# A change to a kernel

A Trainium2 kernel in raw Bass. Each change is traced through the code before it is run; then its result is given, and at the end why.

## The inputs

From the reference program:

~~~python
kernel_name = 'mk_gnn_preln_d4_gnn_r16_2e2a41'
~~~

The reference program's inputs, by name, type and shape:

~~~text
x: float32 [625, 768]
src: int32 [10000]
dst: int32 [10000]
edge_type_3: int32 [10000]
node_type_3: int32 [625]
L0_gnn_W1: float32 [768, 2048]
L0_gnn_a1_src: float32 [4, 512]
L0_gnn_a1_dst: float32 [4, 512]
L0_gnn_b1: float32 [2048]
L0_gnn_W2: float32 [2048, 768]
L0_gnn_a2_src: float32 [1, 768]
L0_gnn_a2_dst: float32 [1, 768]
L0_gnn_b2: float32 [768]
L1_gnn_W1: float32 [768, 2048]
L1_gnn_att_src1: float32 [4, 512]
L1_gnn_att_dst1: float32 [4, 512]
L1_gnn_b1: float32 [2048]
L1_gnn_W2: float32 [2048, 768]
L1_gnn_att_src2: float32 [1, 768]
L1_gnn_att_dst2: float32 [1, 768]
L1_gnn_b2: float32 [768]
L2_gnn_node_emb: float32 [3, 128]
L2_gnn_w_rel1: float32 [3, 896, 896]
L2_gnn_w_root1: float32 [896, 896]
L2_gnn_b1: float32 [896]
L2_gnn_w_rel2: float32 [3, 896, 768]
L2_gnn_w_root2: float32 [896, 768]
L2_gnn_b2: float32 [768]
L2_gnn_w_rel3: float32 [3, 768, 768]
L2_gnn_w_root3: float32 [768, 768]
L2_gnn_b3: float32 [768]
L3_gnn_W1: float32 [768, 768]
L3_gnn_a_src1: float32 [8, 96]
L3_gnn_a_dst1: float32 [8, 96]
L3_gnn_b1: float32 [768]
L3_gnn_W2: float32 [768, 768]
L3_gnn_a_src2: float32 [1, 768]
L3_gnn_a_dst2: float32 [1, 768]
L3_gnn_b2: float32 [768]
~~~

## The kernel

This version passes the check below. Parts that the changes do not touch are left out, as marked.

~~~python
import numpy as np
import concourse.bass as bass
from concourse import mybir
from contextlib import ExitStack
F32, F32R, F16, BF16 = mybir.dt.float32, mybir.dt.float32r, mybir.dt.float16, mybir.dt.bfloat16
U16, I32 = mybir.dt.uint16, mybir.dt.int32
ALU, ACT, AX = mybir.AluOpType, mybir.ActivationFunctionType, mybir.AxisListType
N, D, E, R, TD = 625, 768, 10000, 3, 128
NT = 5
P = N // NT
NP = 628
HC = NP // 2
ET = E // P
EG = 1
NG = ET // EG
SLOTS = 7
MOST = -(-ET // SLOTS)
ETP = SLOTS * MOST
LOADED = 5
BACK = 3
KW = 125
NW = R * N // KW
NB = 18
SP2 = N + 1
DOTS = 2 * NT
BANK = 512
BANKS = 8
STAGED, SPLIT = 3 * 384, 5 * 384
LOADS = 4
WMAX = 384
SLOPE, EPS, ABSENT, FLOOR = 0.2, 1e-5, -1e37, -1e30
PASSES = ((0, 0), (0, 1), (1, 0))
EARLY_K = 4
FIRST_MATRIX = {1: ("project", 1, 0, 256), 2: ("relation", 1, 0, 0, 384), 3: ("project", 3, 0, 384)}
EXACT = 4096.0
CLONES = 2
GAT_HEADS = {0: (4, 512), 1: (4, 512), 3: (8, 96)}
RGCN_IN = {1: 7, 2: 7, 3: 6}
RGCN_CHUNKS = {1: ((0, 384), (384, 256), (640, 256)), 2: ((0, 384), (384, 384)), 3: ((0, 384), (384, 384))}
AGAIN_AFTER = {(0, 1): (0, 1), (0, 2): (2, 3), (1, 0): (4,)}
SCRATCH = 512
class Signals:
    def __init__(self, sems, known):
        self.sems, self.known, self.counts, self.seen = sems, known, dict.fromkeys(sems, 0), {}
    def up(self, name, *key, by=1):
        self.counts[name] += by
        self.seen[key] = (name, self.counts[name])
        return self.sems[name], by
    def same(self, key, *other):
        self.seen[other] = self.seen[key]
    def at(self, *key):
        name, value = self.known.get(key, (next(iter(self.sems)), 1))
        return self.sems[name], value
def groups(w):
    return ((0, 4, 256), (4, 1, 256)) if w <= 256 else ((0, 2, BANK), (2, 2, BANK), (4, 1, BANK))
def tick(l, h, t, lag=3):
    if t == 0:
        yield ("mask_rows", l, h, 0)
    if 0 <= t < NT:
        yield ("score_rows", l, h, t)
    if t + 1 < NT:
        yield ("mask_rows", l, h, t + 1)
    if 1 <= t <= NT:
        yield ("softmax", l, h, t - 1)
    if lag <= t < NT + lag:
        yield ("attention_T", l, h, t - lag)
def normalized(l, d):
    yield ("norm_T", l, d)
    yield ("norm_in", l, d)
def rows_of(s):
    yield ("rows", s)
    yield ("rows_lo", s)
    yield ("dots", s, 0, DOTS)
def wide_heads(l):
    heads = 4
    def chunk(h, i):
        return ("project", l, 2 * h + i, 256)
    def scored(h, d):
        yield ("mask_rows", l, h, d)
        yield ("score_rows", l, h, d)
        if d:
            yield ("softmax", l, h, d - 1)
    if l == 0:
        tiles = [(i, k) for i in range(2) for k in range(6)]
        def k_tile():
            i, k = tiles.pop(0)
            yield ("part", chunk(0, i), k, k + 1)
            yield ("split", chunk(0, i), k + 1)
            if k == 5:
                yield ("rows", chunk(0, i))
# ... lines 91 to 204 left out
def gat_steps(l):
# ... lines 206 to 231 left out
            if t >= 3:
                yield ("attention_T", l, (t - 3) // NT, (t - 3) % NT)
            if d == 2 and h + 1 < heads:
                yield ("spread", l, h + 1)
            if h and d == 4:
                yield ("aggregate", l, h - 1, 0)
            if h > 1 and d == 0:
                yield ("aggregate_rest", l, h - 2, 0)
            if h > 1 and d == 1:
                yield ("elu", l, h - 2, 0)
        h = heads - 1
        yield from (("aggregate", l, h, 0), ("aggregate_rest", l, h, 0), ("elu", l, h, 0), ("elu_sum", l, h, 0), ("elu_high", l, h, 0))
    else:
        yield from wide_heads(l)
    h = heads
    for c in range(3):
        yield ("project2", l, c, 256)
        yield from rows_of(("project2", l, c, 256))
    yield from (("score_sum", l, h), ("spread", l, h), ("scores", l, h))
    for t in range(NT + 2):
        yield from tick(l, h, t, 2)
        if l == 1 and t == 1:
            yield ("split_to", FIRST_MATRIX[2], STAGED // WMAX)
        if t >= 4:
            yield ("output", l, t - 4)
            if t > 4 and l != 3:
                yield from normalized(l + 1, t - 5)
    if l == 3:
        yield ("output", l, 3)
        yield ("output", l, 4)
        return
    if l == 1:
        yield ("pick_rows",)
    yield ("output", l, 3)
# ... lines 266 to 340 left out
    def begin(s, tiles):
        if s in FIRST_MATRIX.values():
            out["early", s] = tiles[:EARLY_K]
    for l, (heads, dh) in GAT_HEADS.items():
        w1, w2 = I[f"W1_{l}"], I[f"W2_{l}"]
        rows = 128 if l < 3 else 96
# ... lines 347 to 375 left out
def build(nc, I, out, known):
    ctx = ExitStack()
    with ctx:
        STEPS = list(steps())
        tiles_of, _ = weight_tiles(I)
        first_tile, W, begun, wend = {}, [], {}, {}
# ... lines 382 to 390 left out
        def ring(columns):
            wide = next(first_tile[s] for s in STEPS if s[0] == "relation")
            at_col, before = [], []
            for n in range(len(W)):
                size = 256 if n < wide else WMAX
                i = (n if n < wide else n - wide) % (columns // size)
                at_col.append(i * size)
                over = [m for m in range(max(0, n - 16), n)
                        if at_col[m] < i * size + size and i * size < at_col[m] + (256 if m < wide else WMAX)]
                before.append(over[-1] if over else None)
            return at_col, before
        stage_col, stage_before = ring(STAGED)
        pair_col, pair_before = ring(SPLIT)
        def staged(n):
            _, rows, w = W[n]
            return stage[:rows, stage_col[n]:stage_col[n] + w]
        def pair(n, part, w=None):
            _, rows, width = W[n]
            return pairs[:rows, part, pair_col[n]:pair_col[n] + (w or width)]
# ... lines 410 to 441 left out
        sems = {n: ctx.enter_context(nc.semaphore(n)) for n in names + dmas}
        G = Signals(sems, known)
        up, at = G.up, G.at
        base = -(-nc.sbuf_base // 32) * 32
        def sb(name, shape, dt, off):
            off = -(-off // 32) * 32
            return nc.alloc_sbuf_tensor_at(name, shape, dt, offset=base + off)
        tile_b = 2 * NP * 4
        XB = sb("XB", [128, 7, 2, NP], F32R, 0)
        o1 = 7 * tile_b
        XA = sb("XA", [128, 9, 2, NP], F32R, o1)
        og = o1 + 9 * tile_b
        def sg(name, shape, dt, size):
            nonlocal og
            t = sb(name, shape, dt, og)
            og += -(-size // 32) * 32
            return t
        Hg = sg("Hg", [P, NT, 2, 1024], F32R, NT * 2 * 1024 * 4)
        AT = sg("AT", [P, NT, 2, NP], F32R, NT * 2 * NP * 4)
# ... lines 461 to 469 left out
        asp = sg("asp", [P, 2, 8, NT], F32, 2 * 8 * NT * 4)
        asq = sg("asq", [P, 2, NT], F32, 2 * NT * 4)
# ... lines 472 to 481 left out
        MT = sb("MT", [128, R, NT, NP], F32R, ol); ol += R * NT * NP * 4
# ... lines 483 to 486 left out
        def sl(name, shape, dt, size):
            nonlocal ol
            t = sb(name, shape, dt, ol)
            ol += -(-size // 32) * 32
            return t
# ... lines 492 to 498 left out
        def sc(name, shape, dt, size):
            nonlocal oc
            t = sb(name, shape, dt, oc)
            oc += -(-size // 32) * 32
            return t
        CW = R * N + 1
# ... lines 505 to 545 left out
        def sa(name, shape, dt, size):
            nonlocal oa
            t = sb(name, shape, dt, oa)
            oa += -(-size // 32) * 32
            return t
# ... lines 551 to 587 left out
        x_scr = nc.dram_tensor("x_scratch", [3, N, D], F32).ap()
        cr_scr = nc.dram_tensor("relation_counts", [N * R, N], U16).ap()
        deg_scr = nc.dram_tensor("relation_degrees", [N * R], F32).ap()
        cn_scr = nc.dram_tensor("edge_counts", [N, NP], U16).ap()
        ps = ctx.enter_context(nc.psum_tensor("ps", [128, BANKS * BANK], F32))
        fill_of, place, user = {}, [], {}
        def slot(q):
            s0 = place[q] * BANK
            return ps[:, s0:min(s0 + 2 * BANK, BANKS * BANK)]
        def halves(q, rows, n=HC):
            return slot(q).rearrange("p (c n) -> p c n", c=2)[:rows, :, :n]
        def pitched(q):
            return slot(q)[:P, :NT * 128].rearrange("p (j c) -> p j c", j=NT)[:, :, :P]
        def h2(ap):
            return ap.rearrange("p (c n) -> p c n", c=2)
        def source(s):
            if s[0] == "project":
                return [(XB, k, 128) for k in range(6)]
            if s[0] == "project2":
                if s[1] == 3:
                    return [(XA, k, 96) for k in range(8)]
                return [(XA, k, 128) if k < 9 else (XB, k - 9, 128) for k in range(16)]
            return [((XB if s[1] == 2 else XA), k, 128) for k in range(RGCN_IN[s[1]])]
        def source_ready(s, k):
            if s[0] == "project":
                return ("input lo", s[1], NT - 1)
            if s[0] == "project2":
                return ("x2 lo", s[1], k) if s[1] == 3 else ("x2 lo", s[1], k // 4, k % 4)
            if s[1] == 1:
                return ("embed lo",) if k == 6 else ("input lo", 2, NT - 1)
            c = next(c for c, (f0, w) in enumerate(RGCN_CHUNKS[s[1] - 1]) if f0 <= 128 * k < f0 + w)
            return ("stage lo", s[1] - 1, c, k - RGCN_CHUNKS[s[1] - 1][c][0] // 128)
        def row_dest(s, s0, n, part, w):
            if s[0] == "project":
                c0 = s[2] * w % 1024
                return Hg[:, s0:s0 + n, part, c0:c0 + w]
            if s[0] == "project2":
                return Hg[:, s0:s0 + n, part, s[2] * w:s[2] * w + w]
            return Hl[:rows_in(s, s0), s0:s0 + n, s[3], part, :w]
        def copied(s):
            return s[0] == "project" and s[-1] == 256
        def psum_rows(q, n, pitch, w, rows=P):
            return slot(q)[:rows, :n * pitch].rearrange("p (n c) -> p n c", n=n)[:, :, :w]
        def rows_in(s, t):
            return P + CLONES if s[0] == "relation" and t == NT - 1 else P
        def att_of(l, h):
            return XB if l == 3 and h % 2 else AT
        gat_projects = [s[1] for s in STEPS if s[0] == "rows" and s[1][0] in ("project", "project2")]
        narrow_projects = [s for s in gat_projects if s[0] == "project" and s[-1] == 256]
        def pieces(s):
            if s[0] == "project" and s[1] == 3:
                return [(4 * s[2] + i, 96 * i, 96) for i in range(4)]
            return [(s[2] if s[0] == "project2" else s[2] % 2, 0, s[3])]
        def last_piece(s):
            _, l, h = s
            heads = GAT_HEADS[l][0]
            if h == heads:
                return ("project2", l, 2, 256)
            return ("project", l, 2 * h + 1, 256) if l < 3 else ("project", l, h // 4, 384)
# ... lines 647 to 661 left out
        def agg_key(l, h, f):
            return (l, h, f) if l < 3 else (l, h)
        def x2_place(l, h, f):
            if l == 3:
                return XA, h
            i = 4 * h + f
            return (XA, i) if i < 9 else (XB, i - 9)
        block = ctx.enter_context(nc.Block())
        @block.tensor
        def _(pe):
# ... lines 672 to 674 left out
            def acquire(*key, banks=2):
# ... lines 676 to 683 left out
                for last_user in sorted({user[b] for b in mine if b in user}):
                    pe.wait_ge(*at("free", last_user))
                for b in mine:
                    user[b] = q
                return q
            pe.wait_ge(*at("ident",))
            for s in STEPS:
                kind = s[0]
                if kind in ("project", "project2", "relation", "part", "early", "late"):
                    k_from, k_to = ((0, EARLY_K) if kind in ("early", "late") else
                                    s[2:] if kind == "part" else (begun.get(s, 0), None))
                    if kind in ("part", "early", "late"):
                        s = s[1]
                    w = s[-1]
                    src = source(s)
                    gs = groups(w)
                    mine = range(len(gs) - 1) if kind == "early" else (
                        range(len(gs) - 1, len(gs)) if kind == "late" else range(len(gs)))
                    qs = ([fill_of["rows", s, g] for g in range(len(gs))] if k_from else
                          [fill_of["rows", s, g] for g in range(len(gs) - 1)] if kind == "late" else [])
                    waited = None
                    for k0 in range(k_from, k_to or len(src), 2):
                        block_k = range(k0, min(k0 + 2, k_to or len(src)))
                        for g in mine:
                            s0, ns, pitch = gs[g]
                            if k0 == 0:
                                qs.append(acquire("rows", s, g, banks=-(-ns * pitch // BANK)))
                                if kind in ("part", "early", "late"):
                                    held.update(range(place[qs[g]], place[qs[g]] - (-ns * pitch // BANK)))
                            for k in block_k:
                                X, xi, rows = src[k]
                                n = first_tile[s] + k
                                if g == len(gs) - 1 and k == 0 and s[:2] == ("relation", 1):
                                    pe.wait_ge(*at("clones in"))
                                if g == mine[0]:
                                    ready = source_ready(s, k)
                                    if kind == "early":
                                        ready = (*ready[:2], NT - 2)
                                    if ready != waited:
                                        waited = ready
                                        pe.wait_ge(*at(*waited))
                                    pe.wait_ge(*at("weights lo", n))
                                for t in range(ns):
                                    m = rows_in(s, s0 + t)
                                    o = slot(qs[g])[:m, t * pitch:t * pitch + w]
                                    for i, (a, b) in enumerate(PASSES):
                                        last = mm(o, X[:rows, xi, a, P * (s0 + t):P * (s0 + t) + m],
                                                  pair(n, b),
                                                  start=k == 0 and i == 0 and t * pitch % BANK == 0,
                                                  stop=k == len(src) - 1 and i == 2, skip_group_check=True)
                                if g == len(gs) - 1 and k < block_k[-1]:
                                    last.then_inc(*up("weights_used", "weights used", n))
                            if block_k[-1] == len(src) - 1:
                                last.then_inc(*up("psum_filled", "filled", "rows", s, g))
                        if block_k[-1] == len(src) - 1:
                            G.same(("filled", "rows", s, len(gs) - 1), "weights used", n)
                        elif kind != "early":
                            last.then_inc(*up("weights_used", "weights used", n))
                elif kind == "rows" and s[1][0] != "combine_rows":
                    for g, (s0, ns, pitch) in enumerate(groups(s[1][-1])):
                        first_bank = place[fill_of["rows", s[1], g]]
                        held.difference_update(range(first_bank, first_bank - (-ns * pitch // BANK)))
                elif kind == "spread":
                    q = acquire(*s)
                    pe.wait_ge(*at("scores col", *s[1:]))
                    hb = heads_order[s[1:]] % 2
                    for j in range(NT):
                        last = nc.tensor.transpose(slot(q)[:P, 128 * j:128 * j + P],
                                                   asad[:, hb, 0, j:j + 1].to_broadcast([P, P]), ident[:P, :P])
                    last.then_inc(*up("psum_filled", "filled", *s))
                elif kind in ("attention_T", "mean_T"):
                    M = prob if kind == "attention_T" else mean
                    d = s[-1]
                    q = acquire(*s)
                    pe.wait_ge(*at("rows ready", *s))
                    for j in range(NT):
                        m = P + CLONES if kind == "mean_T" and j == NT - 1 else P
                        last = nc.tensor.transpose(slot(q)[:m, 128 * j:128 * j + P], M[:, d, P * j:P * j + m],
                                                   ident[:P, :P])
                    last.then_inc(*up("psum_filled", "filled", *s))
                elif kind == "degrees":
                    q = acquire(*s)
                    pe.wait_ge(*at("inverse degrees"))
                    for j in range(NT):
                        last = nc.tensor.transpose(slot(q)[:, 128 * j:128 * j + P],
                                                   inv[:, j, s[1]:s[1] + 1].to_broadcast([P, 128]), ident[:P, :P])
                    last.then_inc(*up("psum_filled", "filled", *s))
                elif kind == "repeats":
                    q = acquire(*s)
                    pe.wait_ge(*at("ones"))
                    for d in range(NT):
                        pe.wait_ge(*at("repeats in", d))
                        for c in range(2):
                            last = mm(halves(q, 128)[:, c, :], ones16[:, :], repeats[:, d, HC * c:HC * c + HC],
                                      start=d == 0, stop=d == NT - 1)
                    last.then_inc(*up("psum_filled", "filled", *s))
                elif kind in ("aggregate", "aggregate_rest"):
                    _, l, h, f = s
# ... lines 782 to 786 left out
                    for c in ((0, 1) if l < 3 else (0,) if first_half else (1,)):
                        if f == 0:
                            pe.wait_ge(*at("att lo", l, h, 2 + 2 * c))
                        for t in range(NT):
                            for i, (a, b) in enumerate(PASSES):
# ... lines 792 to 794 left out
                    if l < 3 or not first_half:
                        last.then_inc(*up("psum_filled", "filled", *key))
                elif kind == "output":
                    _, l, d = s
                    q = acquire(*s)
                    pe.wait_ge(*at("att lo", l, GAT_HEADS[l][0], d))
                    for c in range(2):
                        for t in range(NT):
# ... lines 803 to 806 left out
                        if c == 0 and (l, d) == (3, NT - 1):
                            last.then_inc(*up("psum_filled", "filled first half", *s))
                    last.then_inc(*up("psum_filled", "filled", *s))
                elif kind == "norm_T":
                    q = acquire(*s)
                    pe.wait_ge(*at("norm rows", *s[1:]))
                    rows = hn if s[1] else h_first[:, s[2]]
                    for k in range(6):
                        c0 = k * P if k < 3 else BANK + (k - 3) * P
                        last = nc.tensor.transpose(slot(q)[:, c0:c0 + P], rows[:, 128 * k:128 * k + 128], ident[:P, :P])
                    if s[1] == 2:
                        pe.wait_ge(*at("picks"))
                        for k in range(6):
                            c0 = 3 * P + 1 + CLONES * k
                            last = mm(slot(q)[:, c0:c0 + CLONES], rows[:, 128 * k:128 * k + 128],
                                      pickc[:, s[2], :], start=True, stop=True, skip_group_check=True)
                    last.then_inc(*up("psum_filled", "filled", *s))
                elif kind == "bounds":
                    q = acquire(*s, banks=6)
                    pe.wait_ge(*at("touched"))
                    for side in range(2):
                        for w in range(NB):
                            c0 = (place[q] + 3 * side + w // 6) * BANK + NG * (w % 6)
                            last = nc.tensor.transpose(ps[:1, c0:c0 + NG], touch[:, 1 + side, w:w + 1],
                                                       ident[:NG, :NG])
                    last.then_inc(*up("psum_filled", "filled", *s))
                elif kind == "count" and s[1] < 0:
                    pe.wait_ge(*at("bounds"))
                    _, passes = nc.values_load_multi_w_load_instructions(
                        bounds[0:1, 0, :NW + 1], engines=[mybir.EngineType.PE], min_val=0, max_val=NW * MOST)
                elif kind == "degree_T":
                    q = acquire(*s)
                    pe.wait_ge(*at("relation counts", NW - 1))
                    nc.tensor.transpose(slot(q)[:NW, :KW], deg[:, :], ident[:P, :P]).then_inc(
                        *up("psum_filled", "filled", *s))
                elif kind == "count":
# ... lines 843 to 944 left out
                        last.then_inc(*up("psum_filled", "filled", "combine_tile", c, d, r))
# ... lines 946 to 950 left out
            def load_weights(upto):
                while loaded[0] < min(upto, len(W)):
                    n = loaded[0]
                    ap = W[n][0]
                    if stage_before[n] is not None:
                        sp.wait_ge(*at("weights lo", stage_before[n]))
                    sp.dma_start(staged(n), ap).then_inc(
                        *up(f"weight_in{n % LOADS}", "weights in", n, by=16))
                    loaded[0] += 1
# ... lines 960 to 1006 left out
        def _(pool):
            split = [0]
            def split_lo(upto):
                while split[0] < min(upto, len(W)):
                    n = split[0]
                    pool.wait_ge(*at("weights hi", n))
                    nc.gpsimd.tensor_tensor(pair(n, 1), staged(n), pair(n, 0).bitcast(F32), ALU.subtract).then_inc(
                        *up("weights_lo", "weights lo", n))
                    split[0] += 1
# ... lines 1016 to 1043 left out
            def log_mask(again, d, whole, b):
                pool.wait_ge(*at("log counts", again, d))
                nc.gpsimd.tensor_tensor(lnc[:, d, :N], lnc[:, d, :N], whole[:, b, :N], ALU.add).then_inc(
                    *up("log_mask", "mask", again, d))
            for s in STEPS:
# ... lines 1049 to 1061 left out
                elif kind == "graph":
                    d = s[1]
                    pool.wait_ge(*at("edge counts", d))
                    nc.gpsimd.tensor_scalar(lnc[:, d, :N], cn[:, d % 2, :N], 0.0, ABSENT, ALU.is_equal,
                                            ALU.mult).then_inc(*up("pool_step", "absent", False, d))
                    pool.wait_ge(*at("absent", False, d))
                    pool.wait_ge(*at("self loops", d))
                    nc.gpsimd.tensor_scalar(lnc[:, d, P * d:P * d + P], diag[:, d % 2, :], 0.0, ABSENT, ALU.is_equal,
# ... lines 1070 to 1083 left out
        def _(act):
            A = nc.scalar.activation
            split = [0]
            def split_hi(upto):
                while split[0] < min(upto, len(W)):
                    n = split[0]
                    act.wait_ge(*at("weights in", n))
                    if pair_before[n] is not None:
                        act.wait_ge(*at("weights used", pair_before[n]))
                    A(pair(n, 0), staged(n), ACT.Copy).then_inc(
                        *up("weights_hi", "weights hi", n))
                    split[0] += 1
            def load_x(i):
# ... lines 1097 to 1108 left out
                if kept:
                    act.wait_ge(*at("x stored", i - 5))
                act.dma_start(xl[:, i % 2, c0:c0 + w], src[P * d:P * d + P, c0:c0 + w]).then_inc(
                    *up(f"x_in{i % 2}", "x in", i, by=16))
            def load_vectors(i):
                s = gat_projects[i]
                if i >= 2:
                    act.wait_ge(*at("vectors read", i - 2))
                w = s[3]
                for v, name in enumerate(("a1", "a2")[s[0] == "project2"] + x for x in ("src", "dst")):
                    src = I[f"{name}_{s[1]}"][s[2] * w:s[2] * w + w]
                    act.dma_start(ab[:, i % 2, v, :w], src.partition_broadcast(P)).then_inc(
                        *up(f"att_vec{i % 2}", "vectors in", i, v, by=16))
            def store_x(i, ap, dst):
                act.dma_start(dst, ap).then_inc(*up(f"x_out{i % 2}", "x stored", i, by=16))
            def norm_rows(n, x_ap):
                b = n % 2
                act.wait_ge(*at("norm shift", n))
                l, d = norm_list[n]
                if l:
                    act.wait_ge(*at("filled", "norm_T", *norm_list[n - 1]))
                A(hn[:, :] if l else h_first[:, d], x_ap, ACT.Relu, bias=nb[:, b, :], scale=rstd[:, b, :]).then_inc(
                    *up("norm_rows", "norm rows", *norm_list[n]))
            def row_hi(s, w):
                for g, (s0, ns, pitch) in enumerate(groups(w)):
                    act.wait_ge(*at("filled", "rows", s, g))
                    q = fill_of["rows", s, g]
                    A(row_dest(s, s0, ns, 0, w), psum_rows(q, ns, pitch, w, rows_in(s, s0)), ACT.Copy).then_inc(
                        *up("hi_ready", "rows hi", s, g))
                    if copied(s):
                        i = narrow_projects.index(s)
                        if i and g == 0:
                            act.wait_ge(*at("full read", i - 1))
                        if s[1] and s[2] == g == 0:
                            act.wait_ge(*at("x and bias", xr["output", s[1] - 1, NT - 1]))
                        A(full[:, s0:s0 + ns, :], psum_rows(q, ns, pitch, w), ACT.Copy).then_inc(
                            *up("hi_ready", "rows full", s, g))
                        G.same(("rows full", s, g), "free", q)
            def log_self(d):
                b, wb = d % 2, 1 - d % 2
                act.wait_ge(*at("edge counts", d))
                if d >= 2:
                    act.wait_ge(*at("mask", False, d - 2))
                A(cw[:, wb, :N], cn[:, b, :N], ACT.Ln, bias=tiny[:, :]).then_inc(
                    *up("log_counts", "log edges", d))
                act.wait_ge(*at("self loops", d))
                act.wait_ge(*at("log edges", d))
                A(cw[:, wb, P * d:P * d + P], diag[:, b, :], ACT.Ln, bias=tiny[:, :]).then_inc(
                    *up("log_counts", "log counts", False, d))
            def log_counts(again, d, whole):
                act.wait_ge(*at("at least one", again, d))
                A(whole[:, d % 2, :N], whole[:, d % 2, :N], ACT.Ln).then_inc(
                    *up("log_counts", "log counts", again, d))
            def transposed_hi(s, dest, name):
                d = s[-1]
                act.wait_ge(*at("filled", *s))
                A(dest[:P, 0:NT, 0, P * d:P * d + P], pitched(fill_of[s]), ACT.Copy).then_inc(
                    *up("att_hi", name + " hi", *s[1:]))
# ... lines 1167 to 1170 left out
            for s in STEPS:
# ... lines 1172 to 1179 left out
                elif kind == "count" and s[1] >= 0:
# ... lines 1181 to 1185 left out
                    A(cr[:, w % 2, :].rearrange("p (c n) -> p c n", c=2), halves(q, P, SP2 // 2), ACT.Copy,
                      accum_out=deg[:, w:w + 1]).then_inc(*up("count_rows", "relation counts", w))
                    G.same(("relation counts", w), "free", q)
                elif kind == "graph":
                    log_self(s[1])
                elif kind == "norm_in":
                    l, d = s[1:]
                    q = fill_of["norm_T", l, d]
                    X = XA if l == 2 else XB
# ... lines 1195 to 1211 left out
                elif kind == "scores":
                    l, h = s[1:]
                    n = heads_order[s[1:]]
                    act.wait_ge(*at("filled", "spread", l, h))
                    if n:
                        prev = soft_order[(*list(heads_order)[n - 1], NT - 1)]
                        act.wait_ge(*at("leaky rows", prev))
                    for i, scale in enumerate((1.0, SLOPE)):
                        A(asb[:, i, :N].rearrange("p (j c) -> p j c", j=NT), pitched(fill_of["spread", l, h]), ACT.Copy,
                          scale=scale).then_inc(*up("score_rows", "scores", n, i))
                    G.same(("scores", n, 1), "score rows", l, h)
                    G.same(("scores", n, 1), "free", fill_of["spread", l, h])
# ... lines 1224 to 1367 left out
        def _(dve):
            V = nc.vector
            last_tile = None
            junks, picks_done = [0], [0]
            def stats(n, x_ap):
                b = n % 2
                if n >= 2:
                    dve.wait_ge(*at("norm scale", n - 2))
                for i in range(2):
                    V.bn_stats(bns[:, b, i, :], x_ap[:, 384 * i:384 * i + 384]).then_inc(
                        *up("dve_step", "half stats", n, i))
                dve.wait_ge(*at("half stats", n, 1))
                V.bn_aggr(mv[:, b, :], bns[:, b, :, :].rearrange("p a c -> p (a c)")).then_inc(
                    *up("norm_stats", "norm stats", n))
            bound_steps = iter(range(50))
            def step(instruction):
                key = ("bounds step", next(bound_steps))
                instruction.then_inc(*up("bounds_step", *key))
                dve.wait_ge(*at(*key))
            def minus_hi(out_ap, whole, hi_ap):
                return V.tensor_tensor(out_ap, whole, hi_ap.bitcast(F32), ALU.subtract)
            def finish_tile():
                nonlocal last_tile
                if last_tile is not None:
                    X, xi, m, b, hi, lo = last_tile
                    dve.wait_ge(*at(*hi))
                    if lo[0] == "stage lo":
                        V.scalar_tensor_tensor(out=X[:, xi, 1, :], in0=rl[:, b, :], scalar=0.0,
                                               in1=X[:, xi, 0, :].bitcast(F32), op0=ALU.max,
                                               op1=ALU.subtract).then_inc(*up("x2_lo", *lo))
                    else:
                        minus_hi(X[:m, xi, 1, :], rl[:m, b, :], X[:m, xi, 0, :]).then_inc(*up("x2_lo", *lo))
                last_tile = None
            def transposed_lo(s, dest, name):
                d = s[-1]
                dve.wait_ge(*at(name + " hi", *s[1:]))
                c = slice(P * d, P * d + P)
                minus_hi(dest[:P, 0:NT, 1, c], pitched(fill_of[s]), dest[:P, 0:NT, 0, c]).then_inc(
                    *up("att_lo", name + " lo", *s[1:]))
                G.same((name + " lo", *s[1:]), "free", fill_of[s])
            def sum_relations(d):
# ... lines 1409 to 1413 left out
                T = V.tensor_tensor
# ... lines 1415 to 1425 left out
            def pick_columns(out_of, rows, n, picked=picked):
                for j in range(CLONES):
                    k = picks_done[0]
                    picks_done[0] += 1
                    if k >= 2:
                        dve.wait_ge(*at("pick", k - 2))
                    V.tensor_tensor_reduce(out=picked[:n, k % 2, :N], in0=rows, in1=pick[:n, j, :N], scale=1.0,
                                           scalar=0.0, op0=ALU.mult, op1=ALU.add, accum_out=out_of(j)).then_inc(
                        *up("stage_step", "pick", k))
                return "pick", picks_done[0] - 1
# ... lines 1436 to 1460 left out
            def score_pads(again):
                V.memset(asb[:, :, N:NP], 0.0).then_inc(*up("graph", "score pad", again))
                V.memset(lnc[:, :, N:NP], FLOOR).then_inc(*up("graph", "mask pad", again))
                dve.wait_ge(*at("mask pad", again))
            def mask_again(d):
                if d == 0:
                    dve.wait_ge(*at("stage lo", 2, 1, 2))
                    score_pads(True)
                    dve.wait_ge(*at("graph in"))
                counts = cg_four[:, d, :N] if d < NT - 1 else cg_last[:, :N]
                V.tensor_scalar(lnc[:, d, :N], counts, 0.0, ABSENT, ALU.is_equal, ALU.mult).then_inc(
                    *up("graph", "absent", True, d))
                if d >= 2:
                    dve.wait_ge(*at("mask", True, d - 2))
                V.tensor_scalar(cw_again[:, d % 2, :N], counts, 1.0, None, ALU.max).then_inc(
                    *up("graph", "at least one", True, d))
# ... lines 1477 to 1482 left out
            for s in STEPS:
# ... lines 1484 to 1491 left out
                elif kind == "norm_in":
                    l, d = s[1:]
                    q = fill_of["norm_T", l, d]
                    X = XA if l == 2 else XB
# ... lines 1496 to 1602 left out
                elif kind == "degree_T":
                    dve.wait_ge(*at("filled", *s))
                    V.tensor_copy(deg_T[:, :], slot(fill_of[s])[:NW, :KW]).then_inc(
                        *up("count_step", "degree columns"))
                    G.same(("degree columns",), "free", fill_of[s])
# ... lines 1608 to 1617 left out
                elif kind == "repeats":
                    n = iter(range(20))
                    def note(instruction):
                        key = ("repeat", next(n))
                        instruction.then_inc(*up("repeat_step", *key))
                        dve.wait_ge(*at(*key))
# ... lines 1624 to 1626 left out
                    dve.wait_ge(*at("filled", *s))
                    V.tensor_scalar(h2(marked[:, :]), halves(fill_of[s], 128), 1.0, None, ALU.min).then_inc(
                        *up("repeat_step", "marked"))
                    G.same(("marked",), "free", fill_of[s])
# ... lines 1631 to 1642 left out
                elif kind == "rows_lo":
                    s = s[1]
                    kind = s[0]
                    w = s[-1]
                    if kind == "relation" and s[1:3] == (1, 0) and s[3]:
                        count_columns(s[3])
                    for g, (s0, ns, pitch) in enumerate(groups(w)):
                        q = fill_of["rows", s, g]
                        rows = psum_rows(q, ns, pitch, w, rows_in(s, s0))
                        if copied(s):
                            dve.wait_ge(*at("rows full", s, g))
                            rows = full[:, s0:s0 + ns, :]
                        else:
                            dve.wait_ge(*at("rows hi", s, g))
                        last = minus_hi(row_dest(s, s0, ns, 1, w), rows, row_dest(s, s0, ns, 0, w))
                        last.then_inc(*up("lo_ready", "rows lo", s, g))
                        if kind == "relation":
                            G.same(("rows lo", s, g), "free", q)
                elif kind == "dots":
                    s, first_dot, last_dot = s[1:]
                    w = s[-1]
                    i = gat_projects.index(s)
                    if first_dot == 0:
                        dve.wait_ge(*at("vectors in", i, 1))
                    for g, (s0, ns, pitch) in enumerate(groups(w)):
                        q = fill_of["rows", s, g]
                        rows = full[:, s0:s0 + ns, :] if copied(s) else psum_rows(q, ns, pitch, w)
                        for t in range(ns):
                            for part, c0, pw in pieces(s):
                                for v in range(2):
                                    if not first_dot <= 2 * (s0 + t) + v < last_dot:
                                        continue
                                    j = junks[0]
                                    junks[0] += 1
                                    if j >= 2:
                                        dve.wait_ge(*at("dot", j - 2))
                                    V.tensor_tensor_reduce(
                                        out=junk[:, j % 2, :pw], in0=rows[:, t, c0:c0 + pw],
                                        in1=ab[:, i % 2, v, c0:c0 + pw], scale=1.0, scalar=0.0, op0=ALU.mult,
                                        op1=ALU.add, accum_out=asp[:, v, part, s0 + t:s0 + t + 1]).then_inc(
                                        *up("rows_used", "dot", j))
                        if copied(s):
                            G.same(("dot", junks[0] - 1), "full read", narrow_projects.index(s))
                        else:
                            G.same(("dot", junks[0] - 1), "free", q)
                    if last_dot == DOTS:
                        G.same(("dot", junks[0] - 1), "vectors read", i)
                        G.same(("dot", junks[0] - 1), "dots", s)
                elif kind == "score_sum":
                    l, h = s[1:]
                    n = heads_order[s[1:]]
                    hb = n % 2
                    heads = GAT_HEADS[l][0]
                    dve.wait_ge(*at("dots", last_piece(s)))
                    if n >= 2:
                        dve.wait_ge(*at("filled", "spread", *list(heads_order)[n - 2]))
                    if h == heads:
                        V.tensor_tensor(asq[:, :, :], asp[:, :, 0, :], asp[:, :, 1, :], ALU.add).then_inc(
                            *up("scores_step", "two parts", l))
                        dve.wait_ge(*at("two parts", l))
                        V.tensor_tensor(asad[:, hb, :, :], asq[:, :, :], asp[:, :, 2, :], ALU.add).then_inc(
                            *up("scores_step", "scores col", l, h))
                    elif l < 3:
                        V.tensor_tensor(asad[:, hb, :, :], asp[:, :, 0, :], asp[:, :, 1, :], ALU.add).then_inc(
                            *up("scores_step", "scores col", l, h))
                    else:
                        V.tensor_copy(asad[:, hb, :, :], asp[:, :, h, :]).then_inc(
                            *up("scores_step", "scores col", l, h))
                    dve.wait_ge(*at("scores col", l, h))
                    if n >= 2:
                        prev = list(heads_order)[n - 2]
                        dve.wait_ge(*at("leaky rows", soft_order[(*prev, NT - 1)]))
                    V.tensor_scalar(ad8[:, hb, :], asad[:, hb, 1, :], 1 - SLOPE, None, ALU.mult).then_inc(
                        *up("scores_step", "target scores", l, h))
                elif kind == "mask_rows":
                    l, h, d = s[1:]
                    n = soft_order[s[1:]]
                    dve.wait_ge(*at("score rows", l, h))
                    dve.wait_ge(*at("target scores", l, h))
                    if n >= NT:
                        dve.wait_ge(*at("filled", "attention_T", *list(soft_order)[n - NT]))
# ... lines 1724 to 1742 left out
                elif kind == "elu":
# ... lines 1744 to 1748 left out
                    dve.wait_ge(*at("elu exp", n))
                    V.tensor_scalar(mn[:m, n % 2, :], mn[:m, n % 2, :], 1.0, -1.0, ALU.min, ALU.add).then_inc(
                        *up("elu_step", "elu min", n))
                elif kind == "elu_sum":
# ... lines 1753 to 1757 left out
                    dve.wait_ge(*at("b1 in", l))
                    dve.wait_ge(*at("elu min", n))
                    V.scalar_tensor_tensor(out=h2(rl[:m, n % 2, :]), in0=halves(q, m), scalar=b1t[:m, bcol:bcol + 1],
                                           in1=h2(mn[:m, n % 2, :]), op0=ALU.add, op1=ALU.max).then_inc(
# ... lines 1762 to 1804 left out
                elif kind == "embed_operands":
                    dve.wait_ge(*at("emb in"))
                    V.tensor_copy(ntf[:, :], nti[:, :]).then_inc(*up("embed", "types float"))
                    V.memset(nth[:, N:NP].bitcast(F32), 0.0).then_inc(*up("embed", "types pad"))
                    dve.wait_ge(*at("relation ids"))
                    V.tensor_copy(rid[:, :], rii[:, :]).then_inc(*up("embed", "ids float"))
                    V.tensor_copy(emh[:, 0, :], emf[:, :]).then_inc(*up("embed", "emb hi"))
# ... lines 1812 to 1877 left out
                        dve.wait_ge(*at("filled", "combine_tile", c, d, r))
# ... lines 1879 to 1897 left out
                    dve.wait_ge(*at("filled", "combine_tile", 1, NT - 1, R - 1))
# ... lines 1899 to 1901 left out
def describe(nc, inputs):
    arrays = {}
    for name, a in inputs.items():
        arrays[name] = nc.dram_tensor(f"in_{name}", a.shape, mybir.dt.from_np(a.dtype), kind="ExternalInput").ap()
    return arrays, nc.dram_tensor("out_x", (N, D), F32, kind="ExternalOutput").ap()
# ... lines 1907 to 1916 left out
        rows = 128 if l < 3 else 96
# ... lines 1918 to 1927 left out
def kernel(**inputs):
    import concourse.bacc as bacc
    from concourse.bass_utils import run_bass_kernel_spmd
    arrays = laid_out({n: np.asarray(a) for n, a in inputs.items()})
    known = {}
    for _ in range(2):
        nc = bacc.Bacc("TRN2", target_bir_lowering=False, num_devices=1, dynamic_dma_scratch_size=SCRATCH)
        I, out = describe(nc, arrays)
        known = build(nc, I, out, known)
    r = run_bass_kernel_spmd(nc, [{f"in_{n}": a for n, a in arrays.items()}], core_ids=[0])
    return r.results[0]["out_x"]
~~~

## The check

Each version is built for the chip and then run in the instruction-level simulator with its race detector on. The run must end, and the outputs must be finite and agree with the reference within bounds. A version can fail by a data race, a semaphore race, a deadlock, NaN or inf, wrong values, a read of memory that it has not written, or a refusal by the build. The simulator fills memory that was never written with NaN and refuses most reads of bytes that still belong to an earlier tile.

## Change 1, to the kernel above

~~~diff
--- before.py
+++ after.py
@@ -34,6 +34,7 @@
 FIRST_MATRIX = {1: ("project", 1, 0, 256), 2: ("relation", 1, 0, 0, 384), 3: ("project", 3, 0, 384)}
 EXACT = 4096.0
 CLONES = 2
+BY_ROWS = 4
 GAT_HEADS = {0: (4, 512), 1: (4, 512), 3: (8, 96)}
 RGCN_IN = {1: 7, 2: 7, 3: 6}
 RGCN_CHUNKS = {1: ((0, 384), (384, 256), (640, 256)), 2: ((0, 384), (384, 384)), 3: ((0, 384), (384, 384))}
@@ -244,10 +245,12 @@
     else:
         yield from wide_heads(l)
     h = heads
-    for c in range(3):
+    for c in range(2):
         yield ("project2", l, c, 256)
         yield from rows_of(("project2", l, c, 256))
-    yield from (("score_sum", l, h), ("spread", l, h), ("scores", l, h))
+    last = ("project2", l, 2, 256)
+    yield from (("part_sum", l), last, ("rows", last), ("dots", last, 0, DOTS), ("score_sum", l, h), ("rows_lo", last))
+    yield from (("spread", l, h), ("scores", l, h))
     for t in range(NT + 2):
         yield from tick(l, h, t, 2)
         if l == 1 and t == 1:
@@ -702,6 +705,8 @@
                     qs = ([fill_of["rows", s, g] for g in range(len(gs))] if k_from else
                           [fill_of["rows", s, g] for g in range(len(gs) - 1)] if kind == "late" else [])
                     waited = None
+                    by_rows = s[0] == "project2" and s[2] == 2
+                    k_to = len(src) - BY_ROWS if by_rows else k_to
                     for k0 in range(k_from, k_to or len(src), 2):
                         block_k = range(k0, min(k0 + 2, k_to or len(src)))
                         for g in mine:
@@ -739,6 +744,25 @@
                             G.same(("filled", "rows", s, len(gs) - 1), "weights used", n)
                         elif kind != "early":
                             last.then_inc(*up("weights_used", "weights used", n))
+                    if by_rows:
+                        block_k = range(len(src) - BY_ROWS, len(src))
+                        for g, (s0, ns, pitch) in enumerate(gs):
+                            for t in range(ns):
+                                for k in block_k:
+                                    X, xi, rows = src[k]
+                                    n = first_tile[s] + k
+                                    if s0 + t == 0:
+                                        pe.wait_ge(*at(*source_ready(s, k)))
+                                        pe.wait_ge(*at("weights lo", n))
+                                    for i, (a, b) in enumerate(PASSES):
+                                        last = mm(slot(qs[g])[:P, t * pitch:t * pitch + w],
+                                                  X[:rows, xi, a, P * (s0 + t):P * (s0 + t) + P], pair(n, b),
+                                                  start=False, stop=k == block_k[-1] and i == 2, skip_group_check=True)
+                                    if s0 + t == NT - 1 and k < block_k[-1]:
+                                        last.then_inc(*up("weights_used", "weights used", n))
+                                last.then_inc(*up("psum_filled", "row filled", s, s0 + t))
+                            G.same(("row filled", s, s0 + ns - 1), "filled", "rows", s, g)
+                        G.same(("row filled", s, NT - 1), "weights used", n)
                 elif kind == "rows" and s[1][0] != "combine_rows":
                     for g, (s0, ns, pitch) in enumerate(groups(s[1][-1])):
                         first_bank = place[fill_of["rows", s[1], g]]
@@ -1132,6 +1156,8 @@
             def row_hi(s, w):
                 for g, (s0, ns, pitch) in enumerate(groups(w)):
                     act.wait_ge(*at("filled", "rows", s, g))
+                    if s[0] == "project2" and s[2] == 2:
+                        act.wait_ge(*at("dots", s))
                     q = fill_of["rows", s, g]
                     A(row_dest(s, s0, ns, 0, w), psum_rows(q, ns, pitch, w, rows_in(s, s0)), ACT.Copy).then_inc(
                         *up("hi_ready", "rows hi", s, g))
@@ -1656,7 +1682,7 @@
                             dve.wait_ge(*at("rows hi", s, g))
                         last = minus_hi(row_dest(s, s0, ns, 1, w), rows, row_dest(s, s0, ns, 0, w))
                         last.then_inc(*up("lo_ready", "rows lo", s, g))
-                        if kind == "relation":
+                        if kind == "relation" or s[:1] == ("project2",) and s[2] == 2:
                             G.same(("rows lo", s, g), "free", q)
                 elif kind == "dots":
                     s, first_dot, last_dot = s[1:]
@@ -1668,6 +1694,8 @@
                         q = fill_of["rows", s, g]
                         rows = full[:, s0:s0 + ns, :] if copied(s) else psum_rows(q, ns, pitch, w)
                         for t in range(ns):
+                            if s[0] == "project2" and s[2] == 2:
+                                dve.wait_ge(*at("row filled", s, min(s0 + t | 1, NT - 1)))
                             for part, c0, pw in pieces(s):
                                 for v in range(2):
                                     if not first_dot <= 2 * (s0 + t) + v < last_dot:
@@ -1683,11 +1711,16 @@
                                         *up("rows_used", "dot", j))
                         if copied(s):
                             G.same(("dot", junks[0] - 1), "full read", narrow_projects.index(s))
-                        else:
+                        elif s[0] != "project2" or s[2] < 2:
                             G.same(("dot", junks[0] - 1), "free", q)
                     if last_dot == DOTS:
                         G.same(("dot", junks[0] - 1), "vectors read", i)
                         G.same(("dot", junks[0] - 1), "dots", s)
+                elif kind == "part_sum":
+                    l = s[1]
+                    dve.wait_ge(*at("dots", ("project2", l, 1, 256)))
+                    V.tensor_tensor(asq[:, :, :], asp[:, :, 0, :], asp[:, :, 1, :], ALU.add).then_inc(
+                        *up("scores_step", "two parts", l))
                 elif kind == "score_sum":
                     l, h = s[1:]
                     n = heads_order[s[1:]]
@@ -1697,8 +1730,6 @@
                     if n >= 2:
                         dve.wait_ge(*at("filled", "spread", *list(heads_order)[n - 2]))
                     if h == heads:
-                        V.tensor_tensor(asq[:, :, :], asp[:, :, 0, :], asp[:, :, 1, :], ALU.add).then_inc(
-                            *up("scores_step", "two parts", l))
                         dve.wait_ge(*at("two parts", l))
                         V.tensor_tensor(asad[:, hb, :, :], asq[:, :, :], asp[:, :, 2, :], ALU.add).then_inc(
                             *up("scores_step", "scores col", l, h))
~~~

### Trace

1. Hunks in order.
 - `BY_ROWS = 4`: a constant.
 - `gat_steps`: chunks 0 and 1 keep rows, rows_lo, dots. Chunk 2 becomes part_sum, project2, rows, dots, score_sum, rows_lo, then spread, scores.
 - PE: for chunk 2, `k_to = len(src) - BY_ROWS`.
 - PE: a second block runs the last four k tiles row by row and increments `psum_filled` once per row under "row filled", with aliases for "filled" and "weights used".
 - ACT `row_hi`: an added wait on `("dots", s)`.
 - DVE `rows_lo`: chunk 2 now sets "free".
 - DVE `dots`: a wait on "row filled" per row, and no "free" for chunk 2.
 - DVE `part_sum`: the `asq` sum moves here from `score_sum`.

2. Main loop trips. With l = 0 or 1, `len(src)` is 16, so `k_to` is 12 and k0 takes 0, 2, ..., 10. At k0 = 10, k = 10 increments `weights_used` in the last group, and the tail takes the `elif kind != "early"` branch with n = first + 11. The test `block_k[-1] == len(src) - 1` is never true, so "filled" is not incremented twice. With l = 3 there are 8 tiles: k0 is 0, 2, and the row block takes 4 to 7. Every k is multiplied once per row.

3. Accumulation. `groups(256)` is ((0,4,256),(4,1,256)). Rows 0,1 share the first bank of group 0, rows 2,3 the second, and row 4 has its own. `start` is true at k = 0 for t = 0 and t = 2 (and row 4). Row 1 finds cleared bits and overwrites. The new block uses `start=False` throughout, so it adds to all of them. As the Trainium skill's PSUM page states, a matmul clears bits only with `first_mm`, and none occurs there. The sums are the same.

4. Do the new matmuls wait for their operands? At `s0 + t == 0`, each k waits on `source_ready` and "weights lo". Rows 1 to 4 come later on the same queue. Closed for rows and weights.

5. Does holding four weight tiles block the ring? `pairs` has 1920 columns: seven slots of 256, or five of 384 after the wide point. For l = 0, tile k = 15 waits on use of k = 8, released in the main part. For l = 3 with five slots, k = 7 waits on k = 2, also in the main part. The staging ring (4 or 3 slots) waits only on "weights lo", which ACT and Pool produce without PE's row block. There is no cycle. `split_limit` is partly left out, but `split_hi` goes in order of n, and finishing chunk 2 needs no later tile.

6. Are weights released too early? "weights used" for k = 12, 13, 14 is incremented only at row 4, whose matmul is the last reader of that tile. k = 15 aliases ("row filled", s, 4). The tensor page says MATMULs complete in program order, so each release covers earlier rows.

7. Semaphore values and keys. An unknown key falls silently to the first semaphore at value 1, so each name matters. "row filled" is raised with `(s, s0 + t)` for 0..4 and waited with `min(s0 + t | 1, NT - 1)`, which parses as `(s0+t)|1`: 1, 1, 3, 3, and 4. "filled" of group 0 aliases row 3, that of group 1 row 4. `("dots", ("project2", l, 1, 256))` is the form set by `G.same(..., "dots", s)`. `n` at the last alias is the last tile. `psum_filled` is raised by PE alone in order, and `scores_step` here by DVE alone. No wait can be met by the wrong increment.

8. Bank conflicts between PE and dots. For row 0, DVE waits for row 1, so PE has left the first bank and writes the second. For row 2 it waits for row 3, after which PE writes only group 1's bank. Row 4 waits for itself. `place[q] * BANK` keeps slots bank-aligned. No shared bank is touched at once.

9. Bank conflicts between ACT and DVE. `row_hi` now waits for `("dots", s)`, the last dot, so ACT reads chunk 2 only after all dots. `rows_lo` group g waits for "rows hi" of g. While DVE reads group 0, ACT may read group 1, in another bank. Closed by these two waits.

10. Is "free" complete? For chunk 2 it is ("rows lo", s, g), which follows "rows hi" of g and, on DVE's FIFO, every dot. `kind` is reassigned to `s[0]` and the clause `s[:1] == ("project2",) and s[2] == 2` matches. Chunks 0 and 1 keep the dot alias, whose dot follows their `rows_lo`. Each q gets exactly one "free".

11. Deadlock around the new ACT wait. ACT stands at rows of chunk 2 until the dots end. The dots need PE rows, `junk` turns, and "vectors in" for i. `load_vectors(i)` waits on "vectors read" i - 2, which is chunk 0. Its call site in ACT's loop is left out. If it were after this `row_hi`, ACT would block itself; nothing printed shows that, and two buffers with a wait on i - 2 fit a load ahead. The printed lines give no cycle. `part_sum` on DVE waits on a dot already queued.

12. `score_sum` before `rows_lo`: it waits on "filled spread" and "leaky rows" of head n - 2, both from earlier heads whose attention fed the source of project2. Neither depends on chunk 2's hi or lo rows. PE's spread may acquire chunk 2's banks and wait for "rows lo". DVE reaches that without needing spread. ACT's scores come after `row_hi`. The chain ends.

13. `part_sum` data. Parts 0 and 1 of `asp` are written by dots of chunks 0 and 1 (`pieces` gives part = s[2]). The wait on chunk 1's last dot covers both, since DVE is FIFO with one counter. Chunk 2's dots write part 2, disjoint. `score_sum` keeps `dve.wait_ge(*at("two parts", l))` and its wait on `last_piece`, chunk 2. The previous reader of `asq` was followed by a wait on "scores col". Values are unchanged.

14. Who reads the lo rows of `Hg`? `output` waits only on "att lo" of the last head. That is raised by a DVE subtraction placed after `rows_lo` in the step order, and `rows_lo` itself waited for hi. The order survives the move. Writes into `Hg` still follow "filled", hence PE's earlier aggregate reads.

15. Operand legality: matmul outputs stay within one bank (256 columns at pitch 256), DVE takes one PSUM input per instruction, and no buffer is added.

16. Forecast: a pass. The riskiest access is the dot reading PSUM while PE still fills the same chunk, closed by `min(s0 + t | 1, NT - 1)`, which always waits for the whole bank. What remains uncertain is the left-out placement of vector loads and handling of steps.

Verdict before the run: it passes the check (chance of passing: 88 in 100).

### Result

The version passed the check. It also gave the right result on a Trainium2 chip.

## Why change 1 passed

A near version failed with a data race:

~~~text
PsumBankConflict: PSUM bank conflict (core 0): Activation READ(ps) and the earlier DVE READ(ps) both use PSUM bank 0, partitions 0-31, and nothing orders them: the earlier instruction is DVE instruction #706 and engine Activation is only synchronized with DVE instructions through #676.
[cut]
~~~

From that version to this one:

~~~diff
--- before.py
+++ after.py
@@ -1157,4 +1157,6 @@
                 for g, (s0, ns, pitch) in enumerate(groups(w)):
                     act.wait_ge(*at("filled", "rows", s, g))
+                    if s[0] == "project2" and s[2] == 2:
+                        act.wait_ge(*at("dots", s))
                     q = fill_of["rows", s, g]
                     A(row_dest(s, s0, ns, 0, w), psum_rows(q, ns, pitch, w, rows_in(s, s0)), ACT.Copy).then_inc(
~~~

The easiest place to break was chunk 2's PSUM banks between ACT and DVE. `rows_of` puts `rows_lo` before `dots`, and `rows_lo` waits for "rows hi", so ACT's copy was finished before a dot read the same bank. The change yields `("rows", last), ("dots", last, 0, DOTS)` and only later `("rows_lo", last)`. The dots now wait on PE's "row filled", and ACT's `row_hi` on "filled", which aliases the last row of the group. Neither wait orders ACT against DVE.

The line that restores the order is `act.wait_ge(*at("dots", s))`. "dots" aliases the last dot of the chunk, so ACT starts its copy after every dot read, and `rows_lo` still waits for "rows hi" of its group.

The near version lacks exactly these two lines. Its message names an Activation READ and an earlier DVE READ of `ps` in bank 0, partitions 0-31, with ACT synchronized only through #676 while the read is #706. The instructions are likely `row_hi`'s copy and a chunk 2 dot. The rule that two reads count comes from the message and from the Trainium skill's PSUM page, which includes reads against reads. This version was also right on a chip; the near version on a chip is not run.

The trace in hindsight. Step 9 decided it: it tied ACT's start to the last dot, the order whose absence the near version shows. Step 8 closed the PE side. Step 5 is false where it says "which ACT and Pool produce without PE's row block". For later tiles in the seven-slot ring, tile first+19 reuses the columns of first+12, and `split_hi` waits for that tile's "weights used", which the row block raises. Chunk 2's own tiles do not need this, so no cycle follows. Step 11 rested on the left-out call of `load_vectors`, and step 5 partly on `split_limit`; the result settles both doubts as to a hang.

To carry over. When a reader of PSUM is moved ahead of the step that used to order it after another engine's read, check that a wait still orders the two reads of that bank and quadrant, since reads against reads conflict too.
